# Forward pass of a four-stage graph network with attention and relational messages

A Trainium2 kernel in Tile, and a series of changes to it. Each change is traced through the code, then its result is given.

The kernel turns edge lists into one-hot rows on VectorE and sign rows on ScalarE and multiplies them on TensorE, so that PSUM accumulates edge counts per destination tile in `cnt`, which `counted` moves into `Bc`. The projections and the first attention blocks are written between the 144 steps of that edge loop, and most of their instructions pass through `on`, which keeps them in program order. Weights, bias rows and basis matrices arrive through `Stream` objects that ask for loads a few tiles ahead, and `basis_step` spreads 64 small accumulation steps from the edge loop to the first relational layer, storing each finished group in the DRAM tiles `summed`. After `edges.close()` the pools `psum2` and `late` take over the space for the feed-forward, convolution and relational layers. Semaphores follow from tracked accesses to tiles, and a tile gets its slot when the earlier tile in that slot has had its last access.

## The inputs

The reference program's inputs, by name, type and shape:

~~~text
x: float32 [512, 512]
src: int32 [16896]
dst: int32 [16896]
edge_type_2: int32 [16896]
L0_gnn_Wq: float32 [512, 512]
L0_gnn_bq: float32 [512]
L0_gnn_Wk: float32 [512, 512]
L0_gnn_bk: float32 [512]
L0_gnn_Wv: float32 [512, 512]
L0_gnn_bv: float32 [512]
L0_gnn_Wo: float32 [512, 512]
L0_gnn_bo: float32 [512]
L0_gnn_W1: float32 [512, 1024]
L0_gnn_b1: float32 [1024]
L0_gnn_W2: float32 [1024, 512]
L0_gnn_b2: float32 [512]
L0_gnn_g1: float32 [512]
L0_gnn_be1: float32 [512]
L0_gnn_g2: float32 [512]
L0_gnn_be2: float32 [512]
L1_gnn_lin_W: float32 [512, 512]
L1_gnn_lin_b: float32 [512]
L1_gnn_lin_a: float32 [512]
L1_gnn_conv_W1: float32 [2, 512, 512]
L1_gnn_conv_b1: float32 [2, 512]
L1_gnn_conv_a: float32 [2]
L1_gnn_conv_W2: float32 [2, 512, 512]
L1_gnn_conv_b2: float32 [2, 512]
L1_gnn_bn_gamma: float32 [2, 512]
L1_gnn_bn_beta: float32 [2, 512]
L2_gnn_W: float32 [512, 512]
L2_gnn_b: float32 [512]
L3_gnn_basis1: float32 [30, 512, 512]
L3_gnn_att1: float32 [2, 30]
L3_gnn_gate_w1: float32 [2, 512, 1]
L3_gnn_root1: float32 [512, 512]
L3_gnn_bias1: float32 [512]
L3_gnn_basis2: float32 [30, 512, 512]
L3_gnn_att2: float32 [2, 30]
L3_gnn_gate_w2: float32 [2, 512, 1]
L3_gnn_root2: float32 [512, 512]
L3_gnn_bias2: float32 [512]
~~~

## The kernel

This version passes the check below.

~~~python
from contextlib import ExitStack
import concourse.bass as bass
import concourse.tile as tile
from concourse import mybir
from concourse.masks import make_identity
from concourse._compat import with_exitstack
F32 = mybir.dt.float32
F16 = mybir.dt.float16
BF16 = mybir.dt.bfloat16
I32 = mybir.dt.int32
F32R = mybir.dt.float32r
AF = mybir.ActivationFunctionType
ALU = mybir.AluOpType
AX = mybir.AxisListType
P = 128
N = 512
D = 512
T = N // P
E = 16896
NCH = E // P
H = 8
HD = D // H
NB = 30
KB = NB * T
RB = 4
G = 16
FEW = 4095
LESS = 2.0 ** -12
MARGIN = 2
SIGNED = (18, 18, 18, 18)
BEHIND = 6
AHEAD = 4
EPS = 1e-5
SLOPE = 0.01
FAR = -1e30
HALF = 1984 * LESS
ROUND = 1.5 * 2.0 ** 23
BQ, BK, B1, CB1, CB2, GAM, BET, GW1, GW2, NCOL = 0, 4, 8, 16, 24, 32, 40, 48, 56, 64
CA, AT1, AT2, NSC = 0, 2, 62, 122
ROWS = ["bv", "bo", "g1", "be1", "b2", "g2", "be2", "lin_b", "lin_a", "l2_b", "bias1", "bias2"]
class Stream:
    def __init__(self, loads, ahead):
        self.loads, self.tiles, self.at, self.ahead = loads, [], 0, ahead
        self.start(ahead)
    def start(self, upto):
        while len(self.tiles) < min(upto, len(self.loads)):
            self.tiles.append(self.loads[len(self.tiles)]())
    def take(self):
        self.at += 1
        self.start(self.at + self.ahead - 1)
        return self.tiles[self.at - 1]
@with_exitstack
def gnn_kernel(ctx: ExitStack, tc: tile.TileContext, out: bass.AP, a: dict):
    nc = tc.nc
    const = ctx.enter_context(tc.tile_pool(name="const", bufs=1))
    small = ctx.enter_context(tc.tile_pool(name="small", bufs=2))
    work = ctx.enter_context(tc.tile_pool(name="work", bufs=1))
    wpool = ctx.enter_context(tc.tile_pool(name="w", bufs=3))
    rpool = ctx.enter_context(tc.tile_pool(name="rows", bufs=5))
    spool = ctx.enter_context(tc.tile_pool(name="sums", bufs=2))
    bpool = ctx.enter_context(tc.tile_pool(name="basis", bufs=AHEAD))
    pbas = ctx.enter_context(tc.tile_pool(name="pbas", bufs=1, space=bass.MemoryType.PSUM))
    edges = ExitStack()
    psum = [edges.enter_context(tc.tile_pool(name="psum", bufs=1, space=bass.MemoryType.PSUM))]
    turn = [["sc", "sc", "ps"], 0]
    def pair():
        return psum[0].tile([P, 2, 2, N // 2], F32, tag="sc", name="psc", bufs=2)
    def bank(tag):
        if tag == "sc":
            return pair()[:, 0].rearrange("p i n -> p (i n)")
        return psum[-1].tile([P, 512], F32, tag=tag, name=tag, bufs={"ao": 2, "ps": 1, "acc": 4, "pr": 2, "pg": 1}[tag])
    def ps():
        turn[1] += 1
        return bank(turn[0][turn[1] % len(turn[0])])
    def big(tag):
        return work.tile([P, T, 512], F32, tag=tag, name="big" + tag)
    def nat(ap):
        return ap.rearrange("(k p) f -> p k f", p=P)
    ep = edges.enter_context(tc.tile_pool(name="edges", bufs=1))
    op = edges.enter_context(tc.tile_pool(name="onehot", bufs=BEHIND + 1))
    raw = ExitStack()
    rp = raw.enter_context(tc.tile_pool(name="raw", bufs=1))
    idx = rp.tile([P, 3, P], I32, name="idx")
    idx2 = rp.tile([NCH - P, 3, P], I32, name="idx2")
    for i, name in enumerate(("dst", "src", "edge_type_2")):
        nc.sync.dma_start(idx[:, i, :], a[name][0:P * P].rearrange("(c p) -> c p", p=P))
        nc.sync.dma_start(idx2[:, i, :], a[name][P * P:E].rearrange("(c p) -> c p", p=P))
    x = const.tile([P, T, D], F32, name="x")
    for t in range(T):
        nc.scalar.dma_start(x[:, t, :], a["x"][t * P:(t + 1) * P, :])
    ident = const.tile([P, P], F32, name="ident")
    make_identity(nc, ident)
    share = NCH // T
    span = [(max(0, share * t - MARGIN), min(NCH, share * t + share + MARGIN)) for t in range(T)]
    tiles_of = [[t for t in range(T) if span[t][0] <= c < span[t][1]] for c in range(NCH)]
    lim = rp.tile([P, 2, NCH], F32, name="lim")
    for c0 in range(NCH):
        if c0 and tiles_of[c0] == tiles_of[c0 - 1]:
            continue
        c1 = next((c for c in range(c0, NCH) if tiles_of[c] != tiles_of[c0]), NCH)
        nc.gpsimd.memset(lim[:, 0, c0:c1], float(P * tiles_of[c0][0]))
        nc.gpsimd.memset(lim[:, 1, c0:c1], float(P * tiles_of[c0][-1] + P))
    cols = const.tile([P, NCOL], F32, name="cols")
    nc.gpsimd.dma_start(cols, a["cols"])
    scal = const.tile([P, NSC], F32, name="scal")
    nc.gpsimd.dma_start(scal, a["scal"].to_broadcast([P, NSC]))
    it = rp.tile([P, N], I32, name="it")
    nc.gpsimd.iota(it, pattern=[[1, N]], base=0, channel_multiplier=0)
    Bc = [const.tile([P, T, N], F32, name=f"Bc{r}") for r in range(2)]
    zero = ep.tile([P, P], F16, name="zero")
    nc.gpsimd.memset(zero, 0.0)
    apart = const.tile([P, T, N], BF16, name="apart")
    nc.gpsimd.memset(apart, 1.0)
    def w_load(ap, queue=nc.gpsimd):
        def load():
            t = wpool.tile([P, T, 512], F32, tag="w", name="w")
            queue.dma_start(t, nat(ap))
            return t
        return load
    weights = Stream(
        [w_load(a[n], nc.sync) for n in ("Wq", "Wk", "Wv")] + [w_load(a["Wo"])]
        + [w_load(a["W1"][:, 512 * i:512 * i + 512]) for i in range(2)]
        + [w_load(a["W2"][512 * i:512 * i + 512, :]) for i in range(2)]
        + [w_load(a["lin_WT"])]
        + [w_load(a[n][l]) for l in range(2) for n in ("conv_W1T", "conv_W2T")]
        + [w_load(a[n]) for n in ("l2_W", "root1", "root2")],
        2,
    )
    def row_load(i):
        def load():
            t = rpool.tile([P, 512], F32, tag="row", name="row")
            nc.gpsimd.dma_start(t, a["rows"][i:i + 1, :].to_broadcast([P, 512]))
            return t
        return load
    rows = Stream([row_load(i) for i in range(len(ROWS))], 4)
    def basis_load(l, n, g):
        def load():
            t = bpool.tile([KB, RB, 512], F32, tag="basis", name="basis")
            of = a[f"basis{l + 1}"].rearrange("b (q n j g) o -> (b q) n j g o", q=T, j=4, g=RB)
            nc.sync.dma_start(t, of[:, n, :, g, :])
            return t
        return load
    bases = Stream([basis_load(l, n, g) for l in range(2) for n in range(P // G) for g in range(RB)], 0)
    bases.ahead = AHEAD
    dram = ctx.enter_context(tc.tile_pool(name="dram", bufs=1, space=bass.MemoryType.DRAM))
    summed = [dram.tile([P // G, P, 512], F32, name=f"summed{l}") for l in range(2)]
    wide = [const.tile([P, 64], F32, name=f"wide{l}") for l in range(2)]
    sums = []
    def basis_step(n=1):
        for _ in range(n):
            if bases.at == 2 * P // RB:
                return
            l, at = divmod(bases.at, P // RB)
            t = bases.take()
            n, g = divmod(at, RB)
            if g == 0:
                sums[:] = [pbas.tile([P, 512], F32, tag="bas", name="bas")]
            for j in range(4):
                tc.keep_in_program_order(nc.tensor.matmul(
                    sums[0][32 * j:32 * j + 32, :], lhsT=wide[l][:KB, 24 - 8 * g:56 - 8 * g],
                    rhs=t[:, j, :], start=(g == 0), stop=(g == RB - 1)))
            if g == RB - 1:
                o = spool.tile([P, 512], F32, tag="sums", name="sums")
                nc.scalar.copy(o, sums[0])
                nc.scalar.dma_start(summed[l][n], o)
    def wrel_load(l, r):
        def load():
            t = late.tile([P, T, 512], F32, tag="wrel", name="wrel", bufs=2)
            of = summed[l].rearrange("n (x m) o -> (n x) m o", m=2 * T)
            nc.gpsimd.dma_start(t, of[:, T * r:T * r + T, :])
            return t
        return load
    eps = const.tile([P, 1], F32, name="eps")
    nc.vector.memset(eps, EPS)
    ones = const.tile([P, 1], F32, name="ones")
    nc.vector.memset(ones, 1.0)
    def select():
        vi = rp.tile([P, NB], I32, name="vi")
        nc.gpsimd.iota(vi, pattern=[[-T, NB]], base=0, channel_multiplier=1)
        qi = rp.tile([P, T], I32, name="qi")
        nc.gpsimd.iota(qi, pattern=[[1, T]], base=0, channel_multiplier=0)
        v = rp.tile([P, NB], F32, name="v")
        nc.vector.tensor_copy(v, vi)
        q4 = rp.tile([P, T], F32, name="q4")
        nc.vector.tensor_copy(q4, qi)
        low = rp.tile([P, NB], F32, name="low")
        nc.vector.tensor_scalar(low, v, 0.0, None, op0=ALU.is_ge)
        sel = rp.tile([P, NB], F32, name="sel")
        nc.vector.scalar_tensor_tensor(sel, v, float(T - 1), low, op0=ALU.is_le, op1=ALU.mult)
        pick = rp.tile([P, 5, NB], F32, name="pick")
        nc.vector.tensor_mul(pick[:, 0, :], v, sel)
        att = scal[:, AT1:AT1 + 4 * NB].rearrange("p (x b) -> p x b", b=NB)
        nc.vector.tensor_mul(pick[:, 1:5, :], att, sel[:, None, :].to_broadcast([P, 4, NB]))
        got = rp.tile([P, 5], F32, name="got")
        nc.vector.tensor_reduce(got, pick, AX.X, ALU.add)
        isq = rp.tile([P, T], F32, name="isq")
        nc.vector.tensor_scalar(isq, q4, got[:, 0:1], None, op0=ALU.is_equal)
        for l in range(2):
            nc.gpsimd.memset(wide[l], 0.0)
            for r in range(2):
                at = 1 + 2 * l + r
                nc.vector.tensor_scalar(wide[l][:, 24 + T * r:24 + T * r + T], isq, got[:, at:at + 1], None,
                                        op0=ALU.mult)
    def product(p, pairs):
        for i, (lhsT, rhs) in enumerate(pairs):
            nc.tensor.matmul(p, lhsT=lhsT, rhs=rhs, start=(i == 0), stop=(i == len(pairs) - 1))
    def ts(i):
        return slice(i * P, (i + 1) * P)
    def on(ins):
        return tc.keep_in_program_order(ins)
    def flip(src, s, dst=None):
        p = ps()
        for k in range(T):
            nc.tensor.transpose(p[:, ts(k)], src[:, s, ts(k)], ident)
        p = p.rearrange("q (k n) -> q k n", k=T)
        if dst is None:
            return p
        nc.scalar.copy(dst[:, :, ts(s)], p)
    def stat(name, n=1):
        return small.tile([P, n], F32, name=name, bufs=3)
    def stats(v):
        st = stat("st", 6)
        nc.vector.bn_stats(st, v)
        mv = stat("mv", 2)
        nc.vector.bn_aggr(mv, st)
        sd = stat("sd")
        nc.scalar.activation(sd, mv[:, 1:2], AF.Sqrt, bias=eps)
        rstd = stat("rstd")
        nc.vector.reciprocal(rstd, sd)
        return mv[:, 0:1], rstd
    def norm_relu(to, v):
        mean, rstd = stats(v)
        nm = stat("nm")
        nc.vector.tensor_scalar(nm, mean, rstd, -1.0, op0=ALU.mult, op1=ALU.mult)
        nc.scalar.activation(to, v, AF.Relu, bias=nm, scale=rstd)
    def norm_affine(v, g, b):
        mean, rstd = stats(v)
        nc.vector.scalar_tensor_tensor(v, v, mean, g, op0=ALU.subtract, op1=ALU.mult)
        nc.vector.scalar_tensor_tensor(v, v, rstd, b, op0=ALU.mult, op1=ALU.add)
    far_off = const.tile([P, P], BF16, name="far_off")
    nc.vector.tensor_scalar(far_off, ident, FAR, None, op0=ALU.mult)
    deg = const.tile([P, T], F32, name="deg")
    iot = ep.tile([P, N], F16, name="iot")
    nc.vector.tensor_copy(iot, it)
    key = ep.tile([P, 4, NCH], F32, name="key")
    p = ps()
    pk = p[:, :3 * NCH].rearrange("p (i c) -> p i c", i=3)
    for ix, c0 in ((idx, 0), (idx2, P)):
        n = ix.shape[0]
        kn = rp.tile([n, 3, P], F32, name=f"kn{c0}")
        nc.vector.tensor_copy(kn, ix)
        for i in range(3):
            nc.tensor.transpose(pk[:, i, c0:c0 + n], kn[:, i, :], ident[:n, :n])
    nc.vector.tensor_copy(key[:, 0:2, :], pk[:, 0:2, :])
    nc.vector.tensor_scalar(key[:, 2, :], pk[:, 2, :], 0.0, LESS, op0=ALU.is_equal, op1=ALU.max)
    nc.vector.tensor_scalar(key[:, 3, :], key[:, 1, :], -1.0, 0.5, op0=ALU.mult, op1=ALU.add)
    stray = ep.tile([P, NCH], F32, name="stray")
    flag = const.tile([1, 1], I32, name="flag")
    few = const.tile([1, 1], I32, name="few")
    def look_for_strays():
        over = rp.tile([P, NCH], F32, name="over")
        nc.vector.tensor_tensor(stray, key[:, 0, :], lim[:, 0, :], ALU.is_lt)
        nc.vector.tensor_tensor(over, key[:, 0, :], lim[:, 1, :], ALU.is_ge)
        nc.vector.tensor_add(stray, stray, over)
        some = rp.tile([P, 1], F32, name="some")
        nc.vector.tensor_reduce(some, stray, AX.X, ALU.max)
        p = ps()
        nc.tensor.matmul(p[0:1, 0:1], lhsT=some, rhs=ones, start=True, stop=True)
        nc.vector.tensor_copy(flag, p[0:1, 0:1])
    strayed = dram.tile([2, P, T * N], F32, name="strayed")
    def count_strays():
        far = ep.tile([P, N + 1], F32, name="left")[:, :3 * NCH].rearrange("p (i c) -> p i c", i=3)
        for r in range(2):
            nc.vector.scalar_tensor_tensor(far[:, r, :], key[:, 0, :], 1.0, stray, op0=ALU.add, op1=ALU.mult)
            kind = small.tile([P, N], F32, name="u")
            nc.vector.tensor_scalar(kind[:, :NCH], key[:, 2, :], 1.0, None, op0=(ALU.is_equal, ALU.not_equal)[r])
            nc.vector.tensor_mul(far[:, r, :], far[:, r, :], kind[:, :NCH])
            nc.vector.memset(Bc[r], 0.0)
        nc.vector.tensor_scalar(far[:, 2, :], key[:, 1, :], 1.0, None, op0=ALU.add)
        nc.vector.tensor_scalar(far, far, -1.0, None, op0=ALU.add)
        with tc.For_i(0, NCH, 1):
            hs = op.tile([P, N], F16, name="hs")
            nc.vector.tensor_scalar(hs, iot, far[:, 2, 0:1], None, op0=ALU.is_equal)
            for t in range(T):
                for r in range(2):
                    hd = op.tile([P, P], F16, name="hd")
                    nc.vector.tensor_scalar(hd, iot[:, ts(t)], far[:, r, 0:1], None, op0=ALU.is_equal)
                    p = bank("ps")
                    nc.tensor.matmul(p, lhsT=hd, rhs=hs, start=True, stop=True)
                    nc.vector.tensor_add(Bc[r][:, t, :], Bc[r][:, t, :], p)
            step = small.tile([P, N], F32, name="u")[:, :3 * (NCH - 1)].rearrange("p (i c) -> p i c", i=3)
            nc.vector.tensor_copy(step, far[:, :, 1:])
            nc.vector.tensor_copy(far[:, :, :NCH - 1], step)
        for t in range(T):
            some = small.tile([P, N], F32, name="u")
            nc.vector.tensor_add(some, Bc[0][:, t, :], Bc[1][:, t, :])
            nc.vector.tensor_scalar(apart[:, t, :], some, 0.0, None, op0=ALU.is_equal)
        for r in range(2):
            nc.gpsimd.dma_start(strayed[r], Bc[r].rearrange("p t n -> p (t n)"))
    look_for_strays()
    strays = nc.values_load(flag[0:1, 0:1])
    with tc.If(strays > 0):
        count_strays()
    bases.start(AHEAD)
    made = {}
    made["h"], made["hT"] = big("A"), big("B")
    for t in range(T):
        norm_relu(made["h"][:, t, :], x[:, t, :])
    for t in range(T):
        flip(made["h"], t, made["hT"])
    def project_T(at, tag, name):
        w = weights.take()
        o = made[name] = big(tag)
        for m in range(T):
            p = ps()
            for k in range(T):
                on(nc.tensor.matmul(p, lhsT=w[:, k, ts(m)], rhs=made["hT"][:, k, :], start=(k == 0), stop=(k == T - 1)))
            on(nc.scalar.activation(o[:, m, :], p, AF.Identity, bias=cols[:, at + m:at + m + 1]))
            yield
    def project_v():
        w = weights.take()
        v = made["v"] = big("E")
        bv = rows.take()
        for t in range(T):
            p = ps()
            for k in range(T):
                on(nc.tensor.matmul(p, lhsT=made["hT"][:, k, ts(t)], rhs=w[:, k, :], start=(k == 0), stop=(k == T - 1)))
            on(nc.vector.tensor_add(v[:, t, :], p, bv))
            yield
    signed = [{c0 + i for i in range(c1 - c0) if (i + 1) * SIGNED[t] // (c1 - c0) > i * SIGNED[t] // (c1 - c0)}
              for t, (c0, c1) in enumerate(span)]
    bank_of = {}
    for t in range(T):
        for c in range(*span[t]):
            bank_of.setdefault(c, 0 if c in signed[t] else 1)
    in_bank = [[[c for c in range(*span[t]) if bank_of[c] == b] for b in range(2)] for t in range(T)]
    assert all(len(cs) <= 31 for pair in in_bank for cs in pair)
    kept = {}
    def rows_of(c, keep=on):
        if c in kept:
            return
        w = P * len(tiles_of[c])
        both = "2" if w > P else ""
        hd = op.tile([P, w], F16, name="hd", tag="hd" + both, bufs=4 if both else BEHIND + 1)
        keep(nc.vector.tensor_scalar(hd[:, :w], iot[:, P * tiles_of[c][0]:P * tiles_of[c][0] + w], key[:, 0, c:c + 1],
                                     key[:, 2, c:c + 1], op0=ALU.is_equal, op1=ALU.mult))
        hs = op.tile([P, N], F16, name="hs", tag="hs" + both, bufs=4 if both else BEHIND + 1)
        if bank_of[c] == 0:
            keep(nc.scalar.activation(hs, iot, AF.Sign, bias=key[:, 3, c:c + 1]))
        else:
            keep(nc.vector.tensor_scalar(hs, iot, key[:, 1, c:c + 1], None, op0=ALU.is_equal))
        kept[c] = hd, hs
    def count(c, t, cnt, keep=on):
        hd, hs = kept[c] if t < tiles_of[c][-1] else kept.pop(c)
        b = bank_of[c]
        keep(nc.tensor.matmul(cnt[b], lhsT=hd[:, ts(t - tiles_of[c][0])], rhs=hs,
                              start=(c == in_bank[t][b][0]), stop=(c == in_bank[t][b][-1])))
    def counted(t, cnt):
        left = ep.tile([P, N + 1], F32, name="left")
        on(nc.scalar.copy(left[:, 1:], cnt[0]))
        on(nc.scalar.activation(left[:, 0:1], cnt[0][:, N - 1:N], AF.Copy, scale=-1.0))
        on(nc.scalar.copy(Bc[1][:, t, :], cnt[1]))
        on(nc.vector.tensor_sub(Bc[0][:, t, :], cnt[0], left[:, :N]))
        for held in (cnt[1], Bc[0][:, t, :]):
            on(nc.vector.scalar_tensor_tensor(apart[:, t, :], held, 0.0, apart[:, t, :],
                                              op0=ALU.is_equal, op1=ALU.mult))
    def typed(t, rest):
        for b in range(2):
            v, u = Bc[b][:, t, :], rest[b][:, t, :]
            tc.keep_in_program_order(
                nc.vector.tensor_scalar(u, v, (0.5, 1.0)[b], -HALF, op0=ALU.mult, op1=ALU.add))
            nc.vector.tensor_scalar(v, u, ROUND, -ROUND, op0=ALU.add, op1=ALU.add)
            nc.vector.tensor_sub(u, u, v)
        nc.vector.tensor_add(rest[0][:, t, :], rest[0][:, t, :], rest[1][:, t, :])
        nc.vector.tensor_add(Bc[0][:, t, :], Bc[0][:, t, :], Bc[1][:, t, :])
        nc.vector.tensor_scalar(Bc[1][:, t, :], rest[0][:, t, :], 1 / LESS, 2 * HALF / LESS, op0=ALU.mult, op1=ALU.add)
    def transposed(t):
        total = small.tile([P, N], F32, name="u")
        nc.vector.tensor_add(total, Bc[0][:, t, :], Bc[1][:, t, :])
        loops = small.tile([P, N], F32, name="z")
        nc.scalar.activation(loops, total, AF.Copy, accum_out=deg[:, t:t + 1])
        p = ps()
        for s in range(T):
            nc.tensor.transpose(p[:, ts(s)], total[:, ts(s)], ident)
        nc.scalar.copy(Cl[:, :, ts(t)], p.rearrange("p (s n) -> p s n", s=T))
        nc.vector.tensor_add(Cl[:, t, ts(t)], Cl[:, t, ts(t)], ident)
    NH = N // 2
    ao = {}
    pool = []
    def heads():
        for q in range(2):
            for b in range(2):
                for i in range(2):
                    yield 4 * q + 2 * b + i, 2 * q + i, b
    class Block:
        def __init__(self, part, mt):
            self.part, self.mt, self.ns = part, mt, slice(part * NH, (part + 1) * NH)
        def scores(self):
            qT, kT = made["q"], made["k"]
            self.sc = pool[0].tile([P, H, NH], F32, name="sc")
            for q in range(2):
                p = pair()
                for b in range(2):
                    on(nc.tensor.matmul(
                        p[:, b], lhsT=far_off, rhs=apart[:, self.mt, None, self.ns].to_broadcast([P, 2, NH]),
                        start=True, stop=False))
                for i in range(2):
                    for b in range(2):
                        bs = slice(HD * b, HD * b + HD)
                        on(nc.tensor.matmul(p[:, b, i, :], lhsT=kT[bs, 2 * q + i, ts(self.mt)],
                                            rhs=qT[bs, 2 * q + i, self.ns], start=False, stop=(i == 1)))
                on(nc.scalar.copy(self.sc[:, 4 * q:4 * q + 4, :], p.rearrange("p b i n -> p (b i) n")))
        def shift(self):
            sc = self.sc
            half = pool[0].tile([P, H // 2, NH], F32, name="half", bufs=1)
            on(nc.vector.tensor_max(half, sc[:, 0:4, :], sc[:, 4:8, :]))
            on(nc.vector.tensor_max(half[:, 0:2, :], half[:, 0:2, :], half[:, 2:4, :]))
            on(nc.vector.tensor_max(half[:, 0, :], half[:, 0, :], half[:, 1, :]))
            on(nc.vector.tensor_sub(sc, sc, half[:, 0:1, :].to_broadcast([P, H, NH])))
            on(nc.scalar.activation(sc, sc, AF.Exp, scale=HD ** -0.5))
        def sums(self):
            self.total = bank("ps")[:, :NH]
            for j in range(H):
                on(nc.tensor.matmul(self.total, lhsT=ident, rhs=self.sc[:, j, :], start=(j == 0), stop=(j == H - 1)))
        def weigh(self):
            rec = pool[0].tile([P, NH], F32, name="rec", bufs=1)
            on(nc.vector.reciprocal(rec, self.total))
            on(nc.vector.tensor_mul(self.sc, self.sc, rec[:, None, :].to_broadcast([P, H, NH])))
        def values(self):
            part, mt = self.part, self.mt
            if mt == 0:
                ao[part] = [bank("ao") for _ in range(2)]
                for j in range(2):
                    on(nc.tensor.matmul(ao[part][j], lhsT=zero, rhs=zero[:, 0:1].to_broadcast([P, 512]), start=True, stop=False))
            for s, hp, b in heads():
                on(nc.tensor.matmul(
                    ao[part][hp // 2][HD * b:HD * b + HD, hp % 2 * NH:hp % 2 * NH + NH],
                    lhsT=made["v"][:, mt, (2 * hp + b) * HD:(2 * hp + b + 1) * HD], rhs=self.sc[:, s, :],
                    start=False, stop=False))
            if mt == T - 1:
                for j in range(2):
                    on(nc.tensor.matmul(ao[part][j], lhsT=zero, rhs=zero[:, 0:1].to_broadcast([P, 512]), start=False, stop=True))
                    on(nc.scalar.copy(aoT[:, 2 * j:2 * j + 2, self.ns],
                                      ao[part][j].rearrange("p (i n) -> p i n", i=2)))
    def chain(*gens):
        for g in gens:
            yield from g
    def advance(gen, n=1):
        for _ in range(n):
            next(gen, None)
    proj = chain(project_T(BQ, "C", "q"), project_T(BK, "D", "k"), project_v())
    blocks = [Block(part, mt) for part in range(2) for mt in range(T)]
    order = [(t, c) for t in range(T) for c in range(*span[t])]
    products = (4, 12, 22, 34, 43, 52, 62, 71, 84, 96, 108, 126)
    groups = (27, 38, 48, 57, 67, 76, 86, 93, 102, 112, 119, 132, 139)
    begun = {77: lambda: blocks[0].scores(), 84: lambda: blocks[0].shift(), 98: lambda: blocks[1].scores(),
             129: lambda: blocks[0].sums(), 110: lambda: blocks[1].shift()}
    loose = lambda ins: ins
    for n, (t, c) in enumerate(order):
        at = c - span[t][0]
        keep = on if n > 10 else loose
        if at == 0:
            cnt = [bank("ao") for _ in range(2)]
        if n == 0:
            for _, ahead in order[:BEHIND]:
                rows_of(ahead, keep)
        count(c, t, cnt, keep)
        if n + BEHIND < len(order):
            rows_of(order[n + BEHIND][1], keep)
        if n == 11:
            select()
            raw.close()
            pool.append(edges.enter_context(tc.tile_pool(name="attn", bufs=4)))
            turn[0] = ["ps"]
        if c == span[t][1] - 1:
            counted(t, cnt)
        if n in products:
            advance(proj)
        if n in groups:
            basis_step()
        begun.get(n, lambda: None)()
    for _ in proj:
        pass
    aoT = big("B")
    for j, block in enumerate(blocks):
        block.weigh()
        if j + 2 < len(blocks):
            blocks[j + 2].scores()
        if j:
            blocks[j - 1].values()
        basis_step(1 if j + 2 < len(blocks) else 3)
        if j + 1 < len(blocks):
            blocks[j + 1].sums()
        if j + 2 < len(blocks):
            blocks[j + 2].shift()
    blocks[7].values()
    edges.close()
    psum.append(ctx.enter_context(tc.tile_pool(name="psum2", bufs=1, space=bass.MemoryType.PSUM)))
    turn[0] = ["pr", "pr", "pg"]
    late = ctx.enter_context(tc.tile_pool(name="late", bufs=1))
    Cl = late.tile([P, T, N], F32, name="Cl")
    h = made["h"]
    def rounded(counts, tag):
        r = late.tile([P, T, N], F32R, tag=tag, name=tag)
        for t in range(T):
            nc.gpsimd.tensor_copy(r[:, t, :], counts[:, t, :])
        return counts, r
    def parts(hi, lo):
        return [late.tile([P, T, 512], F32R, tag=t, name=t) if t in "FG" else
                work.tile([P, T, 512], F32R, tag=t, name="big" + t) for t in (hi, lo)]
    def f32(v):
        return v.bitcast(F32)
    def exactly(emit):
        with tc.If(made["few"] > 0) as branch:
            emit(lambda v: v, 1)
        with branch.Else():
            emit(f32, 0)
    def settle(l, h2T, m, xn):
        if l == 0:
            p = flip(h2T, m)
            nc.scalar.copy(xn[0][:, :, ts(m)], p)
            nc.vector.tensor_sub(xn[1][:, :, ts(m)], p, f32(xn[0][:, :, ts(m)]))
        else:
            nc.vector.tensor_add(x[:, :, ts(m)], x[:, :, ts(m)], flip(h2T, m))
    weights.ahead = 3
    w = weights.take()
    bo, g1, be1 = (rows.take() for _ in range(3))
    h1, h1T = big("C"), big("D")
    for t in range(T):
        p = ps()
        product(p, [(aoT[:, k, ts(t)], w[:, k, :]) for k in range(T)])
        v = h1[:, t, :]
        nc.vector.tensor_add(v, p, bo)
        nc.vector.tensor_add(v, v, h[:, t, :])
        norm_affine(v, g1, be1)
        if t:
            flip(h1, t - 1, h1T)
            basis_step(1)
    rest = [late.tile([P, T, N], F32, tag="wrel", name="rest", bufs=2) for _ in range(2)]
    for t in range(T):
        typed(t, rest)
    strays = nc.values_load(flag[0:1, 0:1], engines=[mybir.EngineType.Pool])
    with tc.If(strays > 0):
        for r in range(2):
            for t in range(T):
                some = late.tile([P, N], F32, name="some")
                nc.gpsimd.dma_start(some, strayed[r, :, t * N:(t + 1) * N])
                nc.gpsimd.tensor_add(Bc[r][:, t, :], Bc[r][:, t, :], some)
    w = [weights.take(), weights.take()]
    ff = [big("E"), big("B")]
    for half in range(2):
        ns = slice(half * NH, (half + 1) * NH)
        for i in range(2):
            for m in range(T):
                p = ps()
                product(p[:, :NH], [(w[i][:, k, ts(m)], h1T[:, k, ns]) for k in range(T)])
                at = B1 + T * i + m
                nc.scalar.activation(ff[i][:, m, ns], p[:, :NH], AF.Relu, bias=cols[:, at:at + 1])
                if half == 0 and i == 0 and m == 2:
                    flip(h1, T - 1, h1T)
            basis_step(1)
    w = [weights.take(), weights.take()]
    b2, g2, be2 = (rows.take() for _ in range(3))
    y, hT = big("A"), big("D")
    for t in range(T):
        p = ps()
        product(p, [(ff[i][:, k, ts(t)], w[i][:, k, :]) for i in range(2) for k in range(T)])
        v = y[:, t, :]
        nc.vector.tensor_add(v, p, b2)
        nc.vector.tensor_add(v, v, h1[:, t, :])
        norm_affine(v, g2, be2)
        nc.vector.tensor_add(x[:, t, :], x[:, t, :], v)
        norm_relu(v, x[:, t, :])
        if t > 1:
            flip(y, t - 2, hT)
        transposed(t)
        basis_step(1)
    high = small.tile([P, T], F32, name="high", bufs=1)
    nc.vector.tensor_scalar(high, deg, float(FEW - 1), None, op0=ALU.is_gt)
    p = ps()
    nc.tensor.matmul(p[0:1, 0:T], lhsT=ones, rhs=high, start=True, stop=True)
    sum4 = small.tile([P, 1], F32, name="sum4", bufs=1)
    nc.vector.tensor_reduce(sum4[0:1, :], p[0:1, 0:T], AX.X, ALU.add)
    nc.vector.tensor_scalar(few, sum4[0:1, :], 0.0, None, op0=ALU.is_equal)
    sd = stat("sd4", T)
    nc.scalar.activation(sd, deg, AF.Sqrt, bias=ones)
    dinv = const.tile([P, T], F32, name="dinv")
    nc.vector.reciprocal(dinv, sd)
    made["few"] = nc.values_load(few[0:1, 0:1], engines=[mybir.EngineType.PE])
    Clx = rounded(Cl, "R0")
    w = weights.take()
    lin_b, lin_a = rows.take(), rows.take()
    xn = parts("C", "F")
    acc = [bank("acc") for _ in range(T)]
    def gather(ks):
        def emit(f, c):
            for k in ks:
                for m in range(T):
                    for i in range(2):
                        nc.tensor.matmul(acc[m], lhsT=f(xn[i][:, k, ts(m)]), rhs=Clx[c][:, k, :],
                                         start=(k == 0 and i == 0), stop=(k == T - 1 and i == 1))
        exactly(emit)
    for t in range(T):
        if t == 3:
            flip(y, 3, hT)
            gather((0,))
        p = ps()
        product(p, [(hT[:, k, ts(t)], w[:, k, :]) for k in range(T)])
        if t == 0:
            flip(y, 2, hT)
        z = small.tile([P, 512], F32, name="z")
        nc.vector.tensor_add(z, p, lin_b)
        u = small.tile([P, 512], F32, name="u")
        nc.vector.scalar_tensor_tensor(u, z, 0.0, lin_a, op0=ALU.min, op1=ALU.mult)
        nc.vector.scalar_tensor_tensor(u, z, 0.0, u, op0=ALU.max, op1=ALU.add)
        nc.scalar.copy(xn[0][:, t, :], u)
        nc.vector.tensor_sub(xn[1][:, t, :], u, f32(xn[0][:, t, :]))
        basis_step(t % 2)
    gather((1, 2, 3))
    basis_step(1)
    for l in range(2):
        aT = big("E")
        if l:
            acc = [bank("acc") for _ in range(T)]
            def emit(f, c):
                for m in range(T):
                    product(acc[m], [(f(xn[i][:, k, ts(m)]), Clx[c][:, k, :]) for k in range(T) for i in range(2)])
            exactly(emit)
            basis_step(1)
        for m in range(T):
            p = acc[m]
            if m % 2:
                nc.vector.tensor_copy(aT[:, m, :], p)
            else:
                nc.scalar.copy(aT[:, m, :], p)
        w = weights.take()
        h1T = big("B")
        for m in range(T):
            p = ps()
            product(p, [(w[:, k, ts(m)], aT[:, k, :]) for k in range(T)])
            at = CB1 + T * l + m
            z = small.tile([P, 512], F32, name="z")
            nc.scalar.activation(z, p, AF.Identity, bias=cols[:, at:at + 1])
            u = small.tile([P, 512], F32, name="u")
            nc.vector.tensor_scalar(u, z, 0.0, scal[:, CA + l:CA + l + 1], op0=ALU.min, op1=ALU.mult)
            nc.vector.scalar_tensor_tensor(h1T[:, m, :], z, 0.0, u, op0=ALU.max, op1=ALU.add)
            basis_step(m % 2)
        w = weights.take()
        h2T = big("D")
        if l == 0:
            xn = parts("A", "G")
        for m in range(T):
            p = ps()
            product(p, [(w[:, k, ts(m)], h1T[:, k, :]) for k in range(T)])
            at = CB2 + T * l + m
            v = h2T[:, m, :]
            nc.scalar.activation(v, p, AF.Identity, bias=cols[:, at:at + 1])
            mean, rstd = stats(v)
            at = T * l + m
            sg = stat("sg")
            nc.vector.tensor_mul(sg, rstd, cols[:, GAM + at:GAM + at + 1])
            off = stat("off")
            nc.vector.tensor_mul(off, mean, sg)
            nc.vector.tensor_sub(off, cols[:, BET + at:BET + at + 1], off)
            nc.scalar.activation(v, v, AF.Relu, bias=off, scale=sg)
            if m > 1:
                settle(l, h2T, m - 2, xn)
            if l == 0 and m == 1:
                basis_step(1)
        if l == 0:
            settle(l, h2T, 2, xn)
            basis_step(2)
            settle(l, h2T, 3, xn)
        else:
            basis_step(1)
            settle(l, h2T, 2, xn)
            basis_step(1)
            settle(l, h2T, 3, xn)
            basis_step(3)
    h, hT = big("A"), big("B")
    w = weights.take()
    hs = parts("C", "F")
    for t in range(T):
        norm_relu(h[:, t, :], x[:, t, :])
    for t in range(T):
        flip(h, t, hT)
        p = ps()
        product(p, [(hT[:, k, ts(t)], w[:, k, :]) for k in range(T)])
        nc.scalar.activation(hs[0][:, t, :], p, AF.Copy, scale=dinv[:, t:t + 1])
        nc.vector.scalar_tensor_tensor(hs[1][:, t, :], p, dinv[:, t:t + 1], f32(hs[0][:, t, :]),
                                       op0=ALU.mult, op1=ALU.subtract)
        basis_step(t % 2)
    l2_b, bias = rows.take(), rows.take()
    h = big("D")
    for t in range(T):
        p = ps()
        def emit(f, c):
            product(p, [(Clx[c][:, k, ts(t)], f(hs[i][:, k, :])) for k in range(T) for i in range(2)])
        exactly(emit)
        z = small.tile([P, 512], F32, name="z")
        nc.vector.scalar_tensor_tensor(z, p, dinv[:, t:t + 1], l2_b, op0=ALU.mult, op1=ALU.add)
        u = small.tile([P, 512], F32, name="u")
        nc.vector.scalar_tensor_tensor(u, z, SLOPE, z, op0=ALU.mult, op1=ALU.max)
        nc.vector.tensor_add(x[:, t, :], x[:, t, :], u)
        norm_relu(h[:, t, :], x[:, t, :])
        basis_step((0, 1, 0, 3)[t])
    class Layer:
        def __init__(self, l, h, hT):
            self.h, self.hT, self.root = h, hT, weights.take()
            self.gw = cols[:, (GW1, GW2)[l]:(GW1, GW2)[l] + 8]
            self.gates = bank("pg")
            self.out = []
        def look(self, t):
            flip(self.h, t, self.hT)
            product(self.gates[:, 2 * t:2 * t + 2],
                    [(self.hT[:, k, ts(t)], self.gw[:, 2 * k:2 * k + 2]) for k in range(T)])
        def begin(self, t):
            self.out.append(bank("acc"))
            for k in range(T):
                nc.tensor.matmul(self.out[t], lhsT=self.hT[:, k, ts(t)], rhs=self.root[:, k, :],
                                 start=(k == 0), stop=False)
        def messages(self, tg, tu):
            gate = small.tile([P, T, 2], F32, name="gate")
            nc.scalar.activation(gate.rearrange("p t r -> p (t r)"), self.gates[:, :2 * T], AF.Sigmoid)
            g = [parts(*tags) for tags in tg]
            for r in range(2):
                for t in range(T):
                    v, by = self.h[:, t, :], gate[:, t, r:r + 1]
                    nc.scalar.activation(g[r][0][:, t, :], v, AF.Copy, scale=by)
                    nc.vector.scalar_tensor_tensor(g[r][1][:, t, :], v, by, f32(g[r][0][:, t, :]),
                                                   op0=ALU.mult, op1=ALU.subtract)
            self.uT = []
            turn[0] = ["pr", "pr", "pg"]
            for r in range(2):
                o = big(tu[r])
                for m in range(T):
                    p = ps()
                    def emit(f, c):
                        product(p, [(f(g[r][i][:, k, ts(m)]), Bcx[r][c][:, k, :])
                                    for k in range(T) for i in range(2)])
                    exactly(emit)
                    if m % 2:
                        nc.vector.tensor_copy(o[:, m, :], p)
                    else:
                        nc.scalar.copy(o[:, m, :], p)
                    basis_step(m % 2)
                self.uT.append(o)
            turn[0] = ["pr"]
        def end(self, t, wrel):
            for r in range(2):
                for k in range(T):
                    nc.tensor.matmul(self.out[t], lhsT=self.uT[r][:, k, ts(t)], rhs=wrel[r][:, k, :],
                                     start=False, stop=(r == 1 and k == T - 1))
            return self.out[t]
    Bcx = [rounded(Bc[0], "R0"), rounded(Bc[1], "R1")]
    turn[0] = ["pr"]
    first = Layer(0, h, big("E"))
    first.look(0)
    first.look(1)
    first.begin(0)
    first.look(2)
    basis_step(1)
    first.look(3)
    for t in range(1, T):
        first.begin(t)
    first.messages(("AB", "GF"), "CD")
    basis_step(2 * P // RB)
    bias2 = rows.take()
    for t in range(T):
        nc.vector.tensor_add(x[:, t, :], x[:, t, :], bias2)
    wrel = [wrel_load(0, r)() for r in range(2)]
    second = Layer(1, big("A"), big("B"))
    for t in range(T):
        p = first.end(t, wrel)
        v = second.h[:, t, :]
        nc.vector.tensor_add(v, p, bias)
        nc.scalar.activation(v, v, AF.Relu)
        if t:
            second.look(t - 1)
        if t > 1:
            second.begin(t - 2)
    second.look(3)
    for t in (2, 3):
        second.begin(t)
    wrel = [wrel_load(1, r)() for r in range(2)]
    second.messages(("EF", "GD"), "CE")
    for t in range(T):
        p = second.end(t, wrel)
        o = small.tile([P, 512], F32, name="u")
        nc.vector.tensor_add(o, p, x[:, t, :])
        nc.sync.dma_start(out[ts(t), :], o)
_WHOLE = {"Wq": "L0_gnn_Wq", "Wk": "L0_gnn_Wk", "Wv": "L0_gnn_Wv", "Wo": "L0_gnn_Wo", "W1": "L0_gnn_W1",
          "W2": "L0_gnn_W2", "l2_W": "L2_gnn_W", "basis1": "L3_gnn_basis1", "basis2": "L3_gnn_basis2",
          "root1": "L3_gnn_root1", "root2": "L3_gnn_root2", "x": "x", "src": "src", "dst": "dst",
          "edge_type_2": "edge_type_2"}
_ROWS = {"bv": "L0_gnn_bv", "bo": "L0_gnn_bo", "g1": "L0_gnn_g1", "be1": "L0_gnn_be1", "b2": "L0_gnn_b2",
         "g2": "L0_gnn_g2", "be2": "L0_gnn_be2", "lin_b": "L1_gnn_lin_b", "lin_a": "L1_gnn_lin_a",
         "l2_b": "L2_gnn_b", "bias1": "L3_gnn_bias1", "bias2": "L3_gnn_bias2"}
_COLS = ["L0_gnn_bq", "L0_gnn_bk", "L0_gnn_b1", "L1_gnn_conv_b1", "L1_gnn_conv_b2", "L1_gnn_bn_gamma",
         "L1_gnn_bn_beta"]
def kernel(**inputs):
    import numpy as np
    import concourse.bacc as bacc
    from concourse.bass_utils import run_bass_kernel_spmd
    i = {k: np.asarray(v) for k, v in inputs.items()}
    laid = {k: i[v] for k, v in _WHOLE.items()}
    laid["lin_WT"] = i["L1_gnn_lin_W"].T
    laid["conv_W1T"] = i["L1_gnn_conv_W1"].transpose(0, 2, 1)
    laid["conv_W2T"] = i["L1_gnn_conv_W2"].transpose(0, 2, 1)
    laid["rows"] = np.stack([i[_ROWS[n]] for n in ROWS])
    over_p = [i[n].reshape(-1, P).T for n in _COLS]
    over_p += [i[f"L3_gnn_gate_w{l}"].reshape(2, T, P).transpose(2, 1, 0).reshape(P, 2 * T) for l in (1, 2)]
    laid["cols"] = np.concatenate(over_p, axis=1)
    laid["scal"] = np.concatenate(
        [i[n].reshape(-1) for n in ("L1_gnn_conv_a", "L3_gnn_att1", "L3_gnn_att2")])[None, :]
    nc = bacc.Bacc("TRN2", target_bir_lowering=False, num_devices=1)
    arrays, args = {}, {}
    for name, v in laid.items():
        v = np.ascontiguousarray(v)
        arrays[f"in_{name}"] = v
        args[name] = nc.dram_tensor(f"in_{name}", v.shape, mybir.dt.from_np(v.dtype), kind="ExternalInput").ap()
    res = nc.dram_tensor("res", (N, D), F32, kind="ExternalOutput").ap()
    with tile.TileContext(nc) as tc:
        gnn_kernel(tc, res, args)
    r = run_bass_kernel_spmd(nc, [arrays], core_ids=[0])
    return r.results[0]["res"]
~~~

## The check

Each version is built for the chip and then run in the instruction-level simulator with its race detector on. The run must end, and the outputs must be finite and agree with the reference within bounds. A version can fail by a data race (a PSUM bank conflict among them), a semaphore race, a deadlock, NaN or inf, wrong values, a read of memory that it has not written, or a refusal by the build. The simulator fills memory that was never written with NaN and refuses most reads of bytes that still belong to an earlier tile. Tile gives a tile its slot at its first write; tiles of one tag take their slots in the order in which the code first writes them, while other ready work may be reordered; a deadlock over slots is found when the kernel is built.

## Change 1, to the kernel above

~~~diff
--- before.py
+++ after.py
@@ -522,7 +522,6 @@
             nc.vector.tensor_sub(xn[1][:, :, ts(m)], p, f32(xn[0][:, :, ts(m)]))
         else:
             nc.vector.tensor_add(x[:, :, ts(m)], x[:, :, ts(m)], flip(h2T, m))
-    weights.ahead = 3
     w = weights.take()
     bo, g1, be1 = (rows.take() for _ in range(3))
     h1, h1T = big("C"), big("D")
@@ -558,7 +557,7 @@
                 nc.scalar.activation(ff[i][:, m, ns], p[:, :NH], AF.Relu, bias=cols[:, at:at + 1])
                 if half == 0 and i == 0 and m == 2:
                     flip(h1, T - 1, h1T)
-            basis_step(1)
+            basis_step(1 + i)
     w = [weights.take(), weights.take()]
     b2, g2, be2 = (rows.take() for _ in range(3))
     y, hT = big("A"), big("D")
@@ -617,7 +616,6 @@
         nc.vector.tensor_sub(xn[1][:, t, :], u, f32(xn[0][:, t, :]))
         basis_step(t % 2)
     gather((1, 2, 3))
-    basis_step(1)
     for l in range(2):
         aT = big("E")
         if l:
@@ -626,7 +624,6 @@
                 for m in range(T):
                     product(acc[m], [(f(xn[i][:, k, ts(m)]), Clx[c][:, k, :]) for k in range(T) for i in range(2)])
             exactly(emit)
-            basis_step(1)
         for m in range(T):
             p = acc[m]
             if m % 2:
@@ -665,8 +662,7 @@
             nc.scalar.activation(v, v, AF.Relu, bias=off, scale=sg)
             if m > 1:
                 settle(l, h2T, m - 2, xn)
-            if l == 0 and m == 1:
-                basis_step(1)
+            basis_step(m % 2)
         if l == 0:
             settle(l, h2T, 2, xn)
             basis_step(2)
@@ -674,9 +670,9 @@
         else:
             basis_step(1)
             settle(l, h2T, 2, xn)
-            basis_step(1)
+            basis_step(2)
             settle(l, h2T, 3, xn)
-            basis_step(3)
+            basis_step(2)
     h, hT = big("A"), big("B")
     w = weights.take()
     hs = parts("C", "F")
@@ -703,7 +699,7 @@
         nc.vector.scalar_tensor_tensor(u, z, SLOPE, z, op0=ALU.mult, op1=ALU.max)
         nc.vector.tensor_add(x[:, t, :], x[:, t, :], u)
         norm_relu(h[:, t, :], x[:, t, :])
-        basis_step((0, 1, 0, 3)[t])
+        basis_step(t % 2)
     class Layer:
         def __init__(self, l, h, hT):
             self.h, self.hT, self.root = h, hT, weights.take()
@@ -743,7 +739,6 @@
                         nc.vector.tensor_copy(o[:, m, :], p)
                     else:
                         nc.scalar.copy(o[:, m, :], p)
-                    basis_step(m % 2)
                 self.uT.append(o)
             turn[0] = ["pr"]
         def end(self, t, wrel):
~~~

The change drops `weights.ahead = 3` and redistributes the `basis_step` calls from the feed-forward loop through `Layer.messages`. Two things are to be checked: whether every group of `bases` is consumed and stored into `summed` before `wrel_load` reads it, and whether each `weights` load made with `ahead` at 2 gets a `wpool` slot without waiting on a tile released only by later work.

`bases` has 2 × 8 × 4 = 64 loads. Four steps, `g` from 0 to 3, form a group, and the step with `g == RB - 1` copies the bank and stores it in `summed[l][n]`. The calls come to 13 in `groups`, 12 beside the blocks, 3 with `Wo`, 6 in the feed-forward, 4 after it and 2 in the linear loop, which is 40. The convolution layers take 6 and 9, the two loops after them 2 each, and the call after `first.look(2)` one. That is 60, or 15 whole groups. `basis_step(2 * P // RB)` takes the last four and returns at `bases.at` of 64. Both pairs of `wrel_load` are written after it, and their reads of the DRAM tiles depend on those stores.

With `ahead` at 2, take k asks for load k + 1. `wpool` has three slots, so that load takes the slot of tile k − 2. The double takes are the tight case: take 6 puts tile 7 over `Wo`, tile 4, and take 8 puts tile 9 over tile 6. The last products of both are already written, so no load waits on later work.

Verdict: it passes the check.

Result: the version passed the check.

## Change 2, to the kernel above

~~~diff
--- before.py
+++ after.py
@@ -674,9 +674,9 @@
         else:
             basis_step(1)
             settle(l, h2T, 2, xn)
-            basis_step(1)
+            basis_step(2)
             settle(l, h2T, 3, xn)
-            basis_step(3)
+            basis_step(2)
     h, hT = big("A"), big("B")
     w = weights.take()
     hs = parts("C", "F")
@@ -703,7 +703,7 @@
         nc.vector.scalar_tensor_tensor(u, z, SLOPE, z, op0=ALU.mult, op1=ALU.max)
         nc.vector.tensor_add(x[:, t, :], x[:, t, :], u)
         norm_relu(h[:, t, :], x[:, t, :])
-        basis_step((0, 1, 0, 3)[t])
+        basis_step(t % 2)
     class Layer:
         def __init__(self, l, h, hT):
             self.h, self.hT, self.root = h, hT, weights.take()
@@ -743,7 +743,6 @@
                         nc.vector.tensor_copy(o[:, m, :], p)
                     else:
                         nc.scalar.copy(o[:, m, :], p)
-                    basis_step(m % 2)
                 self.uT.append(o)
             turn[0] = ["pr"]
         def end(self, t, wrel):
~~~

The change regroups the `basis_step` calls after the second convolution, takes fewer in the `l2_b` loop, and removes those in `Layer.messages`. Two things are to be checked: whether the closing `basis_step(2 * P // RB)` completes all remaining groups before `wrel_load` reads `summed`, and whether the back-to-back steps obtain their `basis`, `bas` and `sums` slots in order.

The steps written before the closing call are 13 + 12 through attention, 3 with `Wo`, 4 in the feed-forward, 4 after it and 3 around the linear loop, which is 39. The convolution layers take 5 and 8, the next two loops 2 each, and the call after `first.look(2)` one. That is 57 of 64. Step 57 is `g` of 0 for `n` of 6 in layer 1, so one group stays open across `messages`. `basis_step(2 * P // RB)` runs the seven left: three finish that group and four make the last. Every `wrel_load` is written after it, and its read depends on the stores into `summed`.

At take k the stream asks for load k + 3, which takes the `basis` slot of tile k − 1, whose four matmuls are already written. Step 61 opens a new `bas` tile, and its first matmul waits for `nc.scalar.copy(o, sums[0])` of step 60. The last two `o` tiles reuse the two `sums` slots of groups 13 and 14, whose stores are written earlier. The open group is safe because `messages` writes only `pr` and `pg` banks, never the `pbas` bank. Each wait points backwards.

Verdict: it passes the check.

Result: the version passed the check.

## Change 3, to the kernel above

~~~diff
--- before.py
+++ after.py
@@ -626,7 +626,6 @@
                 for m in range(T):
                     product(acc[m], [(f(xn[i][:, k, ts(m)]), Clx[c][:, k, :]) for k in range(T) for i in range(2)])
             exactly(emit)
-            basis_step(1)
         for m in range(T):
             p = acc[m]
             if m % 2:
@@ -665,8 +664,7 @@
             nc.scalar.activation(v, v, AF.Relu, bias=off, scale=sg)
             if m > 1:
                 settle(l, h2T, m - 2, xn)
-            if l == 0 and m == 1:
-                basis_step(1)
+            basis_step(m % 2)
         if l == 0:
             settle(l, h2T, 2, xn)
             basis_step(2)
~~~

The change removes the `basis_step(1)` after the second layer's `exactly(emit)` and calls `basis_step(m % 2)` in the second convolution loop of both layers. Two things are to be checked: whether the steps consume every group exactly once, with later calls returning harmlessly, before `wrel_load` reads `summed`, and whether the `bas` accumulation keeps its `start` and `stop` order around the `exactly` branches.

There are 64 steps to take. Through attention there are 25, then 3 with `Wo`, 4 in the feed-forward, 4 after it and 3 around the linear loop, which is 39. Layer 0 of the convolutions takes 2 + 2 + 2 and layer 1 takes 2 + 2 + 5, which gives 54. The next loops add 2 and 4, and the call after `first.look(2)` makes 61. `first.messages` asks for four: three take steps 62 to 64, and the fourth returns on `bases.at == 2 * P // RB`. The closing call and those in `second.messages` return the same way. `take` advances `at` once per step, so no group repeats, and `wrel_load` is written after all the stores.

No `emit` contains a `basis_step`. At the `exactly` of layer 1, 45 steps are written, so one group has only its `g` of 0 done. The branch writes the four `acc` banks, and the later branches write `pr` and `pg` banks, while `bas` has its own pool. The Trainium skill, "PSUM — Partial Sum Buffer", says a first matmul clears bits only in its own bank and quadrants, so the open sum survives. The `bas` matmuls keep program order, from `start` at `g` of 0 to `stop` at 3.

Verdict: it passes the check.

Result: the version passed the check.

## Change 4, on top of change 1

~~~diff
--- before.py
+++ after.py
@@ -439,7 +439,7 @@
                     start=False, stop=False))
             if mt == T - 1:
                 for j in range(2):
-                    on(nc.tensor.matmul(ao[part][j], lhsT=zero, rhs=zero[:, 0:1].to_broadcast([P, 512]), start=False, stop=True))
+                    on(nc.tensor.matmul(ao[part][j], lhsT=zero[:, :P], rhs=zero, start=False, stop=True))
                     on(nc.scalar.copy(aoT[:, 2 * j:2 * j + 2, self.ns],
                                       ao[part][j].rearrange("p (i n) -> p i n", i=2)))
     def chain(*gens):
@@ -454,7 +454,7 @@
     products = (4, 12, 22, 34, 43, 52, 62, 71, 84, 96, 108, 126)
     groups = (27, 38, 48, 57, 67, 76, 86, 93, 102, 112, 119, 132, 139)
     begun = {77: lambda: blocks[0].scores(), 84: lambda: blocks[0].shift(), 98: lambda: blocks[1].scores(),
-             129: lambda: blocks[0].sums(), 110: lambda: blocks[1].shift()}
+             104: lambda: blocks[0].sums(), 110: lambda: blocks[1].shift()}
     loose = lambda ins: ins
     for n, (t, c) in enumerate(order):
         at = c - span[t][0]
~~~

The change gives the closing matmul in `Block.values` the operands `zero[:, :P]` and `zero`, and moves `blocks[0].sums()` from step 129 to step 104. Two things are to be checked: whether `rhs=zero` supplies as many columns as `ao[part][j]` has, and whether the single `ps` slot held by `blocks[0].total` is released before the remaining `proj` products need it.

`zero` is `ep.tile([P, P], F16, name="zero")`, 128 columns. In the closing matmul `lhsT=zero[:, :P]` gives 128 output partitions, which is right. The moving operand is now plain `zero`, so it supplies 128 columns, while `ao[part][j]` is a `[P, 512]` bank. The opening matmul still broadcasts one column to 512 and is accepted. The closing one is first written for `mt == T - 1`, by `blocks[3].values()` at `j` of 4, and 128 columns cannot fill an output of 512. The build refuses that call.

From step 11 on, `turn[0]` is `["ps"]`, and that tag has one slot. `sums()` at 104 gives the slot to `blocks[0].total`, whose reader is the `reciprocal` in `weigh`, after the edge loop. The products at 108 and 126 still need the slot. The matmul at 108 waits for that `reciprocal`; the `reciprocal` is kept on VectorE behind `nc.vector.tensor_add(v[:, t, :], p, bv)`; that add waits for the matmul at 108. The circle closes, a second fault. It belongs to slot allocation, which follows the writing of all instructions, so the shape check comes first.

Verdict: the build refuses it.

Result: the version was refused by the build.

~~~text
AssertionError: matmul output free dimension mismatch: expected 128 (rhs free dimension), but got 512
  line 819, in kernel: gnn_kernel(tc, res, args)
  line 490, in gnn_kernel: blocks[j - 1].values()
  line 442, in values: on(nc.tensor.matmul(ao[part][j], lhsT=zero[:, :P], rhs=zero, start=False, stop=True))
~~~

## Change 5, on top of change 1

~~~diff
--- before.py
+++ after.py
@@ -269,7 +269,7 @@
         nc.vector.tensor_copy(flag, p[0:1, 0:1])
     strayed = dram.tile([2, P, T * N], F32, name="strayed")
     def count_strays():
-        far = ep.tile([P, N + 1], F32, name="left")[:, :3 * NCH].rearrange("p (i c) -> p i c", i=3)
+        far = ep.tile([P, 3, NCH], F32, name="far")
         for r in range(2):
             nc.vector.scalar_tensor_tensor(far[:, r, :], key[:, 0, :], 1.0, stray, op0=ALU.add, op1=ALU.mult)
             kind = small.tile([P, N], F32, name="u")
~~~

The change allocates `far` in `count_strays` as its own `[P, 3, NCH]` tile of the `edges` pool instead of a rearranged view of a `left` tile. Two things are to be checked: whether the pool's added bytes fit in SBUF beside the `raw` and `attn` pools, and whether `far` keeps the layout that the `For_i` loop reads and shifts through `step`.

In the version it starts from, `far` is a view of tag `left`, which `counted` needs anyway, so it costs nothing. As its own tile it is 3 × 132 fp32, 1584 bytes padded to 1600, and `edges` goes from 5.875 to 7.4375 KiB. The `raw` pool, under 11 KiB, is closed at `n == 11`, just before `attn` opens, so the two never meet. `attn` needs 4 × 8 for `sc`, 4 for `half` and 1 for `rec`, which is 37 KiB.

Open beside it are `const` with 30.1875, `small` 8.875, `work` 40, `w` 24, `rows` 10, `sums` 4, `basis` 32, `onehot` 14.75 and `edges`, together 171.25 KiB. With `attn` that is 208.25. The Trainium skill, "SBUF — State Buffer", leaves 208 KiB of a partition usable after the descriptor scratch, so `attn` does not fit.

The layout is unaffected. The old view also had shape `[P, 3, NCH]`, and the loop reads `far[:, r, 0:1]` and `far[:, 2, 0:1]`, then shifts columns 1 to 131 down through `step`, with the same indices. What decides is the space for `attn`, which the build cannot place.

Verdict: the build refuses it.

Result: the version was refused by the build.

~~~text
ValueError: Not enough space for pool "attn" with 37 kb per partition, max_allocated=0 in MemoryType.SB. There was 36.59375 kb per partition left
  Pool allocated at kernel.py:473
  line 819, in kernel: gnn_kernel(tc, res, args)
~~~
